# A change to a kernel

A Trainium2 kernel in raw Bass. Each change is traced through the code before it is run; then its result is given, and at the end why.

## The inputs

From the reference program:

~~~python
kernel_name = 'mk_hybrid_d1_jaxref_r8_a47c65'
~~~

The reference program's inputs, by name, type and shape:

~~~text
L0_attn_a_hidden_states: float32 [2, 512, 256]
L0_attn_a_w_qkv: float32 [768, 256]
L0_attn_a_b_qkv: float32 [768]
L0_attn_a_w_out: float32 [256, 256]
L0_attn_a_b_out: float32 [256]
L0_attn_b_q_kernel: float32 [16, 256, 128]
L0_attn_b_kv_kernel: float32 [2, 8, 256, 128]
L0_attn_b_out_kernel: float32 [16, 128, 256]
L0_attn_b_q_norm_scale: float32 [128]
L0_attn_b_k_norm_scale: float32 [128]
L0_ffn_wg_router: float32 [32, 256]
L0_ffn_w_gate: float32 [32, 256, 176]
L0_ffn_w_up: float32 [32, 256, 176]
L0_ffn_w_down: float32 [32, 176, 256]
L0_ffn_ws_gate: float32 [256, 352]
L0_ffn_ws_up: float32 [256, 352]
L0_ffn_ws_down: float32 [352, 256]
~~~

## The kernel

This version passes the check below. Parts that the changes do not touch are left out, as marked.

~~~python
from contextlib import ExitStack
import concourse.bass as bass
import numpy as np
from concourse import mybir
ALU = mybir.AluOpType
ACT = mybir.ActivationFunctionType
F32 = mybir.dt.float32
F32R = mybir.dt.float32r
BF16 = mybir.dt.bfloat16
I32 = mybir.dt.int32
U16 = mybir.dt.uint16
U32 = mybir.dt.uint32
X = mybir.AxisListType.X
P = 128
D = 256
DC = D // P
TOK = 1024
TILES = TOK // P
BATCHES = 2
BT = TILES // BATCHES
SEQ = BT * P
E = 32
TOP_K = 6
F_EXP = 176
F_SH = 352
CAP = 2 * (TOK * TOP_K // E)
SLOTS = E * CAP
ST = 2
MAIN = ST * P
assert CAP == MAIN + P
MOST_FULL = min(E, (TOK * TOP_K) // (MAIN + 1))
ROW = 296
# ... lines 33 to 35 left out
ROUNDS = (MOST_FULL + 7) // 8
F_HALF = F_EXP // 2
GU = 2 * F_EXP
F_TAIL = P // 2
F_MAIN = F_EXP - F_TAIL
assert F_HALF < F_MAIN <= P and F_TAIL < F_MAIN
RING = 3
OUTS = 4
# ... lines 44 to 51 left out
HD = 128
# ... lines 53 to 56 left out
CH = 4
# ... lines 58 to 73 left out
    def __init__(self, engine, sem, base=0):
        self.engine, self.sem, self.base, self.n = engine, sem, base, 0
# ... lines 76 to 80 left out
def program(nc, x_in, w_qkv_a, b_qkv_a, w_out_a, b_out_a, w_qkv_b, w_out_b, q_scale, k_scale, w_router,
            w_shared, w_gate_up, w_down, identity_in, before_in, rope_in, mask_in, slot_rows, expert_out, out):
    with ExitStack() as ctx:
        token_rows = nc.dram_tensor("token_rows", (SLOTS, ROW), F32, kind="Internal").ap()
# ... lines 85 to 91 left out
        x_tok = sb("x_tok", [P, TILES, D])
# ... lines 93 to 99 left out
        before = sb("before", [P, 2, P], BF16)
# ... lines 101 to 118 left out
        pool_turn = sb("pool_turn", [P, 1])
        top = sb("top", [P, TILES, 8])
        over = sb("over", [P, OVER])
# ... lines 122 to 143 left out
        assert at <= OVER
# ... lines 145 to 150 left out
        qkT, at = part(at, 2 * DC, SEQ)
        v_a, at = part(at, BT, D)
        p_a, at = part(at, 2, SEQ)
        pT_a, at = part(at, BT, SEQ)
        ctxT, at = part(at, DC, SEQ)
        b_out_sb, at = part(at, D)
        at = 9728
        route, at = part(at, 6, TILES, E)
        gated, at = part(at, 2, SEQ)
        hid, at = part(at, 2, SEQ)
        yT, at = part(at, DC, TOK)
        rows_out = yT.rearrange("p c n -> p (c n)").rearrange("p (k m d) -> p k m d", k=OUTS, m=ST)
        odd_sums = yT.rearrange("p c n -> p (c n)").rearrange("p (i d) -> p i d", i=TILES)
        rows_in, at = part(at, 2, ST, ROW)
        third_raw, at = part(at, DC * GU + 2 * D)
        gates, at = part(at, E + 1, ST)
# ... lines 167 to 173 stand in the diff
        zeros = over[:, OVER - ZERO:OVER]
        picked = sb("picked", [P, TILES, E], BF16)
        expert_ids = sb("expert_ids", [P, E])
        fuller = sb("fuller", [P, 2, E])
        full_top = sb("full_top", [P, 8 * ROUNDS])
        full_ids = sb("full_ids", [P, 8 * ROUNDS], I32)
        full_count = sb("full_count", [P, 1], I32)
        top_ids = sb("top_ids", [P, TILES, 8], U32)
        slot_ids = sb("slot_ids", [P, TILES, TOP_K], U32)
        row_ids = sb("row_ids", [P, E + 1, ST], U32)
        unfilled = sb("unfilled", [P, E, ST + 1])
        third_id = sb("third_id", [P, 1], U32)
        slot_of = sb("slot_of", [P, ST + 1])
        bank = [ctx.enter_context(nc.psum_tensor(f"bank{k}", [P, 512], F32)) for k in range(8)]
# ... lines 188 to 200 left out
        sums_loaded = [sem(f"sums_loaded{b}") for b in range(BATCHES)]
        def phase(prefix, names):
            return {n: sem(f"{prefix}_{n}") for n in names.split()}
# ... lines 204 to 223 left out
        def split(t, n):
            return t.rearrange("p (c n) -> p c n", c=n)
# ... lines 226 to 243 left out
        def normalising(steps, first, ready, place=BT, n=BT):
            tiles = [x_tok[:, bass.ds(first + i, 1), :].rearrange("p o d -> p (o d)") for i in range(n)]
# ... lines 246 to 254 left out
            for i in range(n):
                yield nc.vector.tensor_scalar(xn[:, place + i, 0:D], tiles[i], mean_var[:, i, 0:1],
                                              row_rstd[:, 0, i:i + 1], ALU.subtract, ALU.mult).then_inc(ready, 1)
# ... lines 258 to 285 left out
        (we_hi, we_lo), at = places(2, at, DC * GU)
# ... lines 287 to 300 left out
        def natural(weights):
            by_half = weights[:, 0:DC * GU].rearrange("p (c k n) -> p c k n", c=DC, k=2)
            return by_half[:, :, :, 0:F_MAIN], by_half[:, :, :, F_MAIN:F_EXP]
        def sorted_parts(weights):
            return [t.rearrange("p (c k n) -> p c k n", c=DC, k=2)
                    for t in (weights[:, 0:2 * DC * F_MAIN], weights[:, 2 * DC * F_MAIN:DC * GU])]
        def down_pieces(w, of):
            more = F_MAIN - F_HALF
            return ((w[0:F_HALF, 0:D], of[:, 0:D]), (w[F_HALF:F_MAIN, 0:D], of[0:more, D:2 * D]),
                    (w[0:F_TAIL, D:2 * D], of[more:F_HALF, D:2 * D]))
        def shared_loads(sp, s, first=0, end=SHT):
            for j in range(first, end):
                if j >= 2:
                    sp.wait_ge(s["whi"], j - 1)
                    sp.wait_ge(s["wlo"], j - 1)
                sp.dma_start(raw[:, j % 2, 0:SW], w_shared[j]).then_inc((s["raw0"], s["raw1"])[j % 2], 16)
        rows_of = token_rows.rearrange("(e r) d -> e r d", r=CAP)
        def expert_traffic(sp, layer, sums):
# ... lines 319 to 323 left out
            def gate_up(e):
                if e >= RING:
                    sp.wait_ge(s["ewlo"], e - RING + 1)
                elif e < 2:
                    sp.wait_ge(s["wlo"], e + 2)
                sp.dma_start(weights_in[e % RING][:, 0:DC * GU], w_gate_up[e]).then_inc(gus[e % RING], 16)
            def down(e):
                if e >= RING:
                    sp.wait_ge(s["dn_mm"], e - RING + 1)
                elif e == RING - 1:
                    sp.wait_ge(s["zeroed"], 1)
                w = weights_in[e % RING][:, DC * GU:]
                for to, of in down_pieces(w, w_down[e]):
                    sp.dma_start(to, of).then_inc(dns[e % RING], 16)
            def rows(e):
                if e >= 2:
                    sp.wait_ge(s["t_mm"], e - 1)
                    sp.wait_ge(s["taken"], e - 1)
                sp.dma_start(rows_in[:, e % 2].rearrange("p m d -> p (m d)"), row_view[e]).then_inc(ins[e % 2], 16)
            for e in range(2):
                gate_up(e)
                down(e)
            if layer == 0:
                sp.wait_ge(cleared, CLEARED)
            gate_up(2)
            down(2)
            sp.wait_ge(sent, 16 * TILES * TOP_K * (layer + 1))
# ... lines 351 to 353 left out
            sp.dma_start(sums[0][0:TOK, :].rearrange("(i p) d -> p i d", p=P), x_tok[:, :, :]) \
                .then_inc(x_stored, 16)
            for e in range(2, 4):
                rows(e)
                gate_up(e + 1)
            for e in range(4, E + 1):
                if e < E:
                    rows(e)
                if e + 1 < E:
                    gate_up(e + 1)
                if e > 4:
# ... lines 365 to 376 stand in the diff
            sp.dma_start(x_tok[:, 0:BT, :], xv[0]).then_inc(x_loaded, 16)
            sp.dma_start(identity[:, :], identity_in).then_inc(x_loaded, 16)
            sp.dma_start(w_raw_a[:, :, :], w_qkv_a.rearrange("(c p) n -> p c n", p=P)).then_inc(wa_loaded, 16)
            sp.dma_start(b_qkv_sb[:, :], b_qkv_a).then_inc(wa_loaded, 16)
            sp.dma_start(x_tok[:, BT:TILES, :], xv[1]).then_inc(const_loaded, 16)
            sp.dma_start(w_out_a_sb[:, :, :], w_out_a.rearrange("(c p) n -> p c n", p=P)) \
                .then_inc(wo_a_loaded, 16)
            sp.dma_start(b_out_sb, b_out_a.partition_broadcast(P)).then_inc(wo_a_loaded, 16)
            sp.dma_start(before[:, :, :].bitcast(U16), before_in).then_inc(const_loaded, 16)
# ... lines 386 to 392 left out
            none = zeros[:, 0:TOK * D // P]
            for _, odd in (sums_0, sums_1):
                sp.dma_start(odd[0:TOK, :].rearrange("(p m) d -> p (m d)", p=P), none).then_inc(cleared, 16)
            sp.dma_start(w_out_b_sb[:, :, :], w_out_b.rearrange("n p d -> p n d")).then_inc(wb_loaded, 16)
            shared_loads(sp, f[0], end=2)
            sp.wait_ge(a["x"], 2 * BATCHES)
# ... lines 399 to 409 left out
            sp.wait_ge(f[1]["routed"], PLACES)
# ... lines 411 to 414 left out
            for b in range(BATCHES):
                sp.wait_ge(x_summed, BATCHES + b + 1)
                sp.dma_start(out[b * SEQ:(b + 1) * SEQ, :].rearrange("(i p) d -> p i d", p=P),
                             x_tok[:, BT * b:BT * (b + 1), :]).then_inc(x_stored, 16)
            sp.wait_ge(x_stored, 16 * (2 + BATCHES))
        def attention_a_pe(pe):
            pe.wait_ge(x_loaded, 32)
            with pe.Fori(0, BATCHES) as b:
                pe.wait_ge(a["xn"], BT * b + BT)
                transpose_batch(a["xnT"])
                pe.wait_ge(a["whi"], 1)
# ... lines 426 to 476 left out
        def count_earlier(pe, s, k):
            first, n = s.groups[k]
            pe.wait_ge(s["routed"], PICKS + PLACES * k)
            for i in range(first, first + n):
                to = s.counts_in[k][:, (i - first) * E:(i - first + 1) * E]
# ... lines 482 to 489 left out
        def logits_by_token(pe, s, k):
            first, n = s.groups[k]
# ... lines 492 to 497 left out
        def turn_pair(pe, s, k):
            first, n = s.groups[k]
            to = bank[k + 1]
# ... lines 501 to 505 left out
        def route_pe(pe, s, first_xn):
            pe.wait_ge(const_loaded, 64)
            pe.wait_ge(a["wlo"], 2)
            for hb in range(BATCHES):
                if hb == 0:
                    pe.wait_ge(first_xn, BT * (BATCHES + 1))
# ... lines 512 to 532 left out
        def ffn_pe(pe, layer):
# ... lines 534 to 536 left out
            def up(j, h):
                u = 2 * j + h
                tok = slice(h * SEQ, (h + 1) * SEQ)
                if h == 0:
                    pe.wait_ge(s["whi"], j + 1)
                    pe.wait_ge(s["wlo"], j + 1)
                if u == 1 and layer == 0:
                    pe.wait_ge(s["routed"], LOGITS + PLACES)
# ... lines 545 to 580 left out
            for u in range(1, 2 * SHT):
                up(u // 2, u % 2)
                if layer and u == 2:
                    pe.wait_ge(s["routed"], LOGITS + 2 * PLACES)
# ... lines 585 to 598 left out
            def turn_rows(e):
                pe.wait_ge((s["in0"], s["in1"])[e % 2], 16 * (e // 2) + 16)
                if e < 2:
                    pe.wait_ge(s["x"], TILES // 2)
                else:
                    pe.wait_ge(s["tlo"], e - 1)
                for c in range(DC):
                    for m in range(ST):
                        last = nc.tensor.transpose(bank[e % 2][:, c * MAIN + m * P:c * MAIN + (m + 1) * P],
                                                   rows_in[:, e % 2, m, c * P:(c + 1) * P], identity[:, :])
                last.then_inc(s["t_mm"], 1)
            def hidden_part(out, par, part, n):
                for c in range(DC):
                    x = slice(c * MAIN, c * MAIN + n)
                    last = matmul3(out, stationary(we_hi[:, par], c, part), stationary(we_lo[:, par], c, part),
                                   xe_hi[:, par, x], xe_lo[:, par, x], c == 0, c == DC - 1)
                return last
            def gate_up(e):
                par = e % 2
                pe.wait_ge(s["whi"], e + SHT + 1)
                pe.wait_ge(s["ewlo"], e + 1)
                pe.wait_ge(s["thi"], e + 1)
                pe.wait_ge(s["tlo"], e + 1)
                if e >= 2:
                    pe.wait_ge(s["h"], e - 1)
                hidden_part(bank[2 + par][0:F_MAIN, 0:MAIN], par, 0, MAIN)
                hidden_part(bank[2 + par][:, MAIN:2 * MAIN], par, 2, MAIN).then_inc(s["eg_mm"], 1)
                hidden_part(bank[4 + par][0:F_MAIN, 0:MAIN], par, 1, MAIN).then_inc(s["eu_mm"], 1)
            def down_rows(e):
                par = e % 2
                w = weights_in[e % RING][:, DC * GU:]
                pe.wait_ge((s["dn0"], s["dn1"], s["dn2"])[e % RING], 48 * (e // RING) + 48)
                if e == 0:
                    pe.wait_ge(s["zeroed"], 2)
                pe.wait_ge(s["h"], e + 1)
                if e >= 2:
                    pe.wait_ge(s["copied"], ST * (e - 1))
                for m in range(ST):
                    of = slice(m * D, (m + 1) * D)
                    x = slice(m * P, (m + 1) * P)
                    nc.tensor.matmul(bank[6 + par][:, of], h_sb[0:F_MAIN, par, x], w[0:F_MAIN, 0:D], start=True, stop=False)
                    x = slice(MAIN + m * P, MAIN + (m + 1) * P)
                    last = nc.tensor.matmul(bank[6 + par][:, of], h_sb[0:F_MAIN, par, x], w[0:F_MAIN, D:2 * D],
                                            start=False, stop=True)
# ... lines 643 to 654 stand in the diff
                for c in range(DC):
# ... lines 656 to 680 stand in the diff
            pe.wait_ge(bb["wlo"], 2 * DC)
            pe.wait_ge(wb_loaded, 32)
            def batch_transposes(b):
                pe.wait_ge(bb["xn"], BT * b + BT)
                if b:
                    pe.wait_ge(bb["v"], K_CHUNKS * BT * b)
                transpose_batch(bb["xnT"])
            s = f[1]
            def turn_first():
                pe.wait_ge(bb["xn"], BT * (BATCHES + 1))
# ... lines 691 to 709 left out
            def project(t, c):
                n = CHUNKS * t + c
                if t == TILES - 1:
                    if c < DC:
                        pe.wait_ge(s["turned"], c + 1)
                    elif c == 2:
                        pe.wait_ge(s["routed"], LOGITS)
# ... lines 717 to 733 left out
            def transposed(t, m):
# ... lines 735 to 744 left out
                last.then_inc(bb["t_mm"], 1)
# ... lines 746 to 796 left out
            for t in range(TILES):
                more = t + 1 < TILES
# ... lines 799 to 843 left out
        def attention_a_act(act):
            act.wait_ge(wa_loaded, 32)
            nc.scalar.activation(wa_hi, w_raw_a, ACT.Copy).then_inc(a["whi"], 1)
            act.wait_ge(const_loaded, 64)
            nc.scalar.activation(wr_hi[:, :, :], w_raw_router, ACT.Copy).then_inc(a["whi"], 1)
            with act.Fori(0, BATCHES) as b:
                for c in range(DC):
                    act.wait_ge(a["xnT"], DC * b + c + 1)
                    nc.scalar.activation(xT_hi[:, c, 0:SEQ], bank[c][:, :], ACT.Copy).then_inc(a["xhi"], 1)
# ... lines 853 to 856 left out
                def exponentials(q):
# ... lines 858 to 860 left out
                    nc.scalar.activation(p_a[:, q % 2, :], bank[SCORE_BANKS[q]][:, :], ACT.Exp, bias=nb[:, q, 0:1],
                                         scale=1.0 / 16.0, accum_out=lsum[:, q, 0:1]).then_inc(a["exp"], 1)
                def copy_probs(q):
                    act.wait_ge(a["pt_mm"], BT * b + q + 1)
                    nc.scalar.activation(pT_a[:, :, q * P:(q + 1) * P], split(bank[2 + q % 2][:, :], BT),
                                         ACT.Copy).then_inc(a["pt"], 1)
# ... lines 867 to 875 left out
        def shared_weights_act(act, s, j):
# ... lines 877 to 879 left out
            nc.scalar.activation(wf_hi[:, j % 2, :], raw[:, j % 2, 0:SW], ACT.Copy).then_inc(s["whi"], 1)
        def route_exponentials(act, s, k):
            act.wait_ge(s["routed"], LOGITS + PLACES * k)
            nc.scalar.activation(s.routes[k][:, 1], s.routes[k][:, 0], ACT.Exp).then_inc(routed_exp, 1)
        def round_pair(act, s, k):
            first, n = s.groups[k]
# ... lines 886 to 888 left out
        def ffn_act(act, layer):
            s = f[layer]
            def split_tokens(hb):
# ... lines 892 to 896 left out
                nc.scalar.activation(hid[:, hb, :], bank[6 + hb][:, :], ACT.Copy).then_inc(s["logitT"], 1)
# ... lines 898 to 906 left out
            for u in range(2 * SHT):
# ... lines 908 to 911 left out
                nc.scalar.activation(gated[:, h, :], bank[4 + 3 * h][:, :], ACT.Silu).then_inc(s["silu"], 1)
# ... lines 913 to 917 left out
                nc.scalar.activation(h_hi[:, h, :], hid[:, h, :], ACT.Copy).then_inc(s["hhi"], 1)
# ... lines 919 to 922 left out
            for h in range(2):
                act.wait_ge(s["d_mm"], s.earlier["d_mm"] + 2 * (SHT - 1) + h + 1)
                nc.scalar.activation(yT[:, 0, h * SEQ:(h + 1) * SEQ], bank[2 * h][:, :], ACT.Copy) \
                    .then_inc(s["y0"], 1)
            def split_gate_up(e):
                act.wait_ge((s["gu0"], s["gu1"], s["gu2"])[e % RING], 16 * (e // RING) + 16)
                if e >= 2:
                    act.wait_ge(s["eu_mm"], e - 1)
                for to, of in zip(sorted_parts(we_hi[:, e % 2]), natural(weights_in[e % RING])):
                    last = nc.scalar.activation(to, of, ACT.Copy)
                last.then_inc(s["whi"], 1)
            def split_rows(e):
                act.wait_ge(s["t_mm"], e + 1)
                if e >= 2:
                    act.wait_ge(s["eu_mm"], e - 1)
                nc.scalar.activation(xe_hi[:, e % 2, :], bank[e % 2][:, :], ACT.Copy).then_inc(s["thi"], 1)
            def silu(e):
                act.wait_ge(s["eg_mm"], e + 1)
                if e == 0:
                    act.wait_ge(x_stored, 16 * (layer + 1))
                if e >= 2:
                    act.wait_ge(s["h"], e - 1)
                nc.scalar.activation(gate_sb[:, e % 2, :], bank[2 + e % 2][:, :], ACT.Silu).then_inc(s["gate"], 1)
            def copy_result(e):
                par = e % 2
                act.wait_ge(s["dn_mm"], e + 1)
                act.wait_ge(s["taken"], e + 1)
                if e >= OUTS:
                    act.wait_ge((s["out0"], s["out1"])[par], 16 * ST * ((e - OUTS) // 2 + 1))
# ... lines 952 to 957 stand in the diff
            split_rows(1)
# ... lines 959 to 970 stand in the diff
                for to, of in zip(sorted_parts(we_hi[:, 0]), natural(landed)):
                    last = nc.scalar.activation(to, of, ACT.Copy)
                last.then_inc(s["whi"], 1)
            def more_rows(j):
                act.wait_ge(s["t_mm"], j + (E + 1))
                both = split(xe_hi[:, 0, :], DC)
                nc.scalar.activation(both[:, :, 0:P], split(bank[0][:, :], DC)[:, :, 0:P], ACT.Copy) \
                    .then_inc(s["thi"], 1)
            def more_down(j):
# ... lines 980 to 1010 stand in the diff
            w_raw = split(w_raw_b, DC)
            for c in range(DC):
                nc.scalar.activation(halves[:, 0, c * WB:(c + 1) * WB], w_raw[:, c, 0:WB], ACT.Copy) \
                    .then_inc(bb["whi"], 1)
                nc.scalar.activation(wb(0, c, CHUNKS - 1), w_raw[:, c, WB:QKV_B], ACT.Copy).then_inc(bb["whi"], 1)
            KQ = K_CHUNKS + Q_CHUNKS
            def round_rows(b):
                for c in range(DC):
                    act.wait_ge(bb["xnT"], DC * b + c + 1)
                    nc.scalar.activation(xT_hi[:, c, 0:SEQ], bank[c][:, :], ACT.Copy).then_inc(bb["xhi"], 1)
            def square(t, c):
                act.wait_ge(bb["proj"], CHUNKS * t + c + 1)
                src = bank[c % 2][:, :]
                if c < KQ:
# ... lines 1025 to 1027 left out
                    for h in range(CH):
                        of = slice(h * HD, (h + 1) * HD)
# ... lines 1030 to 1032 left out
                else:
                    k = (c - KQ) * CH * HD
                    nc.scalar.activation(v_b[:, t % 3, k:k + CH * HD], src, ACT.Copy).then_inc(bb["v"], 1)
            def copy_transposed(t, m):
                c = T_ORDER[m]
                act.wait_ge(bb["t_mm"], KQ * t + m + 1)
# ... lines 1039 to 1042 left out
                nc.scalar.activation(dst, split(bank[2][:, :], CH), ACT.Copy).then_inc(bb["t"], 1)
            def exponentials(t, g):
# ... lines 1045 to 1049 left out
                for h in range(2):
                    last = nc.scalar.activation(p_b[:, n % 2, h, keys], s_b[:, n % 2, h, keys], ACT.Exp,
                                                bias=nb[:, n % 4, h:h + 1],
                                                scale=rqs[:, t % 2, 2 * g + h:2 * g + h + 1],
                                                accum_out=lsum[:, n % 4, h:h + 1])
                last.then_inc(bb["exp"], 1)
            def copy_probs(t, g):
# ... lines 1057 to 1061 left out
                nc.scalar.activation(pT_b[:, n % 2, k, :], split(bank[3][:, :], 2)[:, k, :],
                                     ACT.Copy).then_inc(bb["pt"], 1)
            def copy_encoded(t, g):
# ... lines 1065 to 1067 left out
                nc.scalar.activation(encT[:, 2 * g:2 * g + 2, :], split(bank[7][:, 0:D], 2),
                                     ACT.Copy).then_inc(bb["e"], 1)
# ... lines 1070 to 1076 left out
            for t in range(TILES):
                more = t + 1 < TILES
                for g in range(NKV):
                    if g == 0 and more and (t + 1) % BT == 0:
                        round_rows((t + 1) // BT)
                    if g == 0 and t == TILES - 2:
                        for c in range(DC):
                            act.wait_ge(s["xnT"], c + 1)
                            nc.scalar.activation(early_xT[:, c, :], bank[c][:, :], ACT.Copy).then_inc(s["turned"], 1)
# ... lines 1086 to 1122 left out
        def attention_a_dve(dve):
            dve.wait_ge(x_loaded, 32)
            normalise(Steps(dve, a["step"]), 0, a["xn"])
            dve.wait_ge(a["whi"], 1)
            nc.vector.tensor_tensor(wa_lo, w_raw_a, wa_hi.bitcast(F32), ALU.subtract).then_inc(a["wlo"], 1)
            dve.wait_ge(const_loaded, 64)
            dve.wait_ge(a["whi"], 2)
            nc.vector.tensor_tensor(wr_lo[:, :, :], w_raw_router, wr_hi[:, :, :].bitcast(F32), ALU.subtract) \
                .then_inc(a["wlo"], 1)
            with dve.Fori(0, BATCHES) as b:
# ... lines 1133 to 1160 left out
                for k in range(2):
                    dve.wait_ge(a["o_mm"], 2 * b + k + 1)
                    xt = x_tok[:, bass.ds(BT * b + 2 * k, 2), :]
                    nc.vector.tensor_tensor(xt, xt, split(bank[6 + k][:, :], 2), ALU.add).then_inc(a["x"], 1)
                assert steps.n == STEPS_A, steps.n
        def add_sums(dve, layer, b):
            dve.wait_ge(sums_loaded[b], 32 * (layer + 1))
            xt = x_tok[:, BT * b:BT * (b + 1), :]
            nc.vector.tensor_tensor(xt, xt, odd_sums[:, BT * b:BT * (b + 1), :], ALU.add).then_inc(x_summed, 1)
        def shared_weights_dve(s, j):
            nc.vector.wait_ge(s["whi"], j + 1)
            nc.vector.tensor_tensor(wf_lo[:, j % 2, :], raw[:, j % 2, 0:SW],
                                    wf_hi[:, j % 2, :].bitcast(F32), ALU.subtract).then_inc(s["wlo"], 1)
        def rest_of_pair(dve, s, k):
            first, n = s.groups[k]
# ... lines 1176 to 1179 left out
        def choosing(dve, s, steps, k):
            first, n = s.groups[k]
            tiles = range(first, first + n)
# ... lines 1183 to 1187 left out
            yield nc.vector.tensor_tensor(r[:, 0], s.logits_in[k], spread(small[:, 0, of], E), ALU.subtract) \
                .then_inc(s["routed"], 1)
# ... lines 1190 to 1212 left out
            yield nc.vector.tensor_tensor(picked[:, of, :], r[:, 3], r[:, 4], ALU.add).then_inc(s["routed"], 1)
# ... lines 1214 to 1223 left out
            yield nc.vector.tensor_tensor(xn[:, place:place + n, D:ID], r[:, 2], spread(small[:, 2, of], E),
                                          ALU.mult).then_inc(s["routed"], 1)
        def placing(dve, s, steps, k):
            first, n = s.groups[k]
# ... lines 1228 to 1234 left out
            yield nc.vector.tensor_tensor(r[:, 5], before_me, r[:, 4], ALU.add).then_inc(s["counted"], 1)
# ... lines 1236 to 1245 left out
            yield nc.vector.scalar_tensor_tensor(slot_ids[:, of, :], slots, -1.0, nowhere, ALU.add, ALU.add) \
                .then_inc(s["routed"], 1)
# ... lines 1248 to 1250 left out
        def ffn_dve(dve, layer, between=None):
# ... lines 1252 to 1276 left out
            if layer == 0:
                split_tokens(0)
                dve.wait_ge(a["x"], 2 * BATCHES)
# ... lines 1280 to 1330 left out
            nc.vector.memset(turn[:, :], 0.0).then_inc(s["routed"], 1)
# ... lines 1332 to 1340 left out
            for k in range(TILES // 2):
                dve.wait_ge(s["yt_mm"], s.earlier["yt_mm"] + k + 1)
                xt = x_tok[:, 2 * k:2 * k + 2, :]
                nc.vector.tensor_tensor(xt, xt, split(bank[4 + k][:, :], 2), ALU.add).then_inc(s["x"], 1)
            def split_rows(e):
                if e >= 2:
                    dve.wait_ge(s["eu_mm"], e - 1)
# ... lines 1348 to 1350 left out
            def take(e):
# ... lines 1352 to 1354 left out
                nc.vector.tensor_tensor(row_ids[:, e, :], rows_in[:, par, :, ID], unfilled[:, e, 0:ST],
                                        ALU.max).then_inc(s["taken"], 1)
            def hidden(e):
                par = e % 2
                dve.wait_ge(s["gate"], e + 1)
                dve.wait_ge(s["eu_mm"], e + 1)
                if e >= 2:
                    dve.wait_ge(s["dn_mm"], e - 1)
                if e == 0:
                    dve.wait_ge(s["zeroed"], 2)
                nc.vector.tensor_tensor(h_sb[0:F_MAIN, par, 0:MAIN], gate_sb[0:F_MAIN, par, 0:MAIN],
                                        bank[4 + par][0:F_MAIN, 0:MAIN], ALU.mult)
                nc.vector.tensor_tensor(h_sb[0:F_TAIL, par, MAIN:2 * MAIN], gate_sb[0:F_TAIL, par, MAIN:2 * MAIN],
                                        bank[2 + par][F_TAIL:P, MAIN:2 * MAIN], ALU.mult).then_inc(s["h"], 1)
            def split_gate_up(e):
                dve.wait_ge(s["whi"], e + SHT + 1)
                if e >= 2:
                    dve.wait_ge(s["eu_mm"], e - 1)
                for to, of, hi in zip(sorted_parts(we_lo[:, e % 2]), natural(weights_in[e % RING]),
                                      sorted_parts(we_hi[:, e % 2])):
                    last = nc.vector.tensor_tensor(to, of, hi.bitcast(F32), ALU.subtract)
                last.then_inc(s["ewlo"], 1)
            split_gate_up(0)
            split_gate_up(1)
            for e in range(2):
                split_rows(e)
                take(e)
            for e in range(E):
                hidden(e)
                if e + 2 < E:
# ... lines 1385 to 1391 stand in the diff
                    last = nc.vector.tensor_tensor(to, of, hi.bitcast(F32), ALU.subtract)
                last.then_inc(s["ewlo"], 1)
            def more_rows(j):
                dve.wait_ge(s["thi"], j + (E + 1))
# ... lines 1396 to 1424 stand in the diff
                add_sums(dve, layer, b)
        def split_weights_b(c):
            w_raw = split(w_raw_b, DC)
            nc.vector.wait_ge(bb["whi"], 2 * c + 2)
            part_hi = halves[:, 0, c * WB:(c + 1) * WB]
            nc.vector.tensor_tensor(halves[:, 1, c * WB:(c + 1) * WB], w_raw[:, c, 0:WB],
                                    part_hi.bitcast(F32), ALU.subtract).then_inc(bb["wlo"], 1)
            nc.vector.tensor_tensor(wb(1, c, CHUNKS - 1), w_raw[:, c, WB:QKV_B],
                                    wb(0, c, CHUNKS - 1).bitcast(F32), ALU.subtract).then_inc(bb["wlo"], 1)
# ... lines 1434 to 1436 left out
        def attention_b_dve(dve):
            s = f[1]
            KQ = K_CHUNKS + Q_CHUNKS
            dve.wait_ge(x_summed, BATCHES)
# ... lines 1441 to 1443 left out
            def rest_of_rows(b):
                for c in range(DC):
                    dve.wait_ge(bb["xhi"], DC * b + c + 1)
                    nc.vector.tensor_tensor(xT_lo[:, c, 0:SEQ], bank[c][:, :], xT_hi[:, c, 0:SEQ].bitcast(F32),
                                            ALU.subtract).then_inc(bb["xlo"], 1)
            def residual(t):
                dve.wait_ge(bb["o_mm"], NKV * (t + 1))
                xt = x_tok[:, t, :]
                nc.vector.tensor_tensor(xt, xt, bank[4][:, 0:D], ALU.add).then_inc(bb["x"], 1)
            def rotate(t, c, newton):
# ... lines 1454 to 1462 left out
                for half in range(2):
                    to = slice(half * HD // 2, (half + 1) * HD // 2)
# ... lines 1465 to 1470 left out
            def maximum(t, g, newton):
                n = NKV * t + g
                first = 0 if t % BT else P
# ... lines 1474 to 1536 left out
            for t in range(TILES):
                more = t + 1 < TILES
# ... lines 1539 to 1546 left out
                if t == TILES - 1:
                    dve.wait_ge(bb["x"], TILES - 2)
                    dve.wait_ge(bb["t_mm"], KQ * TILES)
# ... lines 1550 to 1608 left out
        def make_tables(pool):
            pool.wait_ge(rope_loaded, 16 * 7)
            pool.wait_ge(f[0]["hlo"], 2 * SHT)
            for k in range(4):
                nc.gpsimd.tensor_tensor(tables[:, k], rope_raw[:, k % 2],
                                        scales_raw[:, k, :].unsqueeze(1).to_broadcast([P, BT, HD]), ALU.mult) \
                    .then_inc(bb["tab"], 1)
        def ffn_pool(pool, layer, sums, between=None):
            s = f[layer]
            for g, (first, n) in enumerate(s.groups):
                if first + n == TILES:
                    if layer:
                        pool.wait_ge(bb["x"], TILES)
                    else:
                        pool.wait_ge(s["routed"], 1)
                    nc.gpsimd.memset(third_raw[:, DC * GU + D:], 0.0).then_inc(s["zeroed"], 1)
                pool.wait_ge(s["routed"], PLACES * (g + 1))
                for i in range(first, first + n):
                    for k in range(TOP_K):
                        nc.gpsimd.indirect_dma_start(
                            out=token_rows, out_offset=bass.IndirectOffsetOnAxis(ap=slot_ids[:, i, k:k + 1], axis=0),
                            in_=xn[:, xn_tile(i), :], in_offset=None, bounds_check=SLOTS - 1, oob_is_err=False) \
                            .then_inc(sent, 16)
            if between:
                between(pool)
            def add_rows(e):
                k, par = e // 2, e % 2
                outs = (s["out0"], s["out1"])[par]
                if k:
                    pool.wait_ge(outs, 16 * ST * k)
                for m in range(ST):
                    pool.wait_ge(s["copied"], ST * e + m + 1)
                    nc.gpsimd.indirect_dma_start(
                        out=sums[par], out_offset=bass.IndirectOffsetOnAxis(ap=row_ids[:, e, m:m + 1], axis=0),
# ... lines 1643 to 1696 stand in the diff
        def _(pool):
            nc.gpsimd.iota(expert_ids[:, :], pattern=[[1, E]], base=0, channel_multiplier=0,
                           allow_small_or_imprecise_dtypes=True).then_inc(made, 1)
            nc.gpsimd.memset(zeros, 0.0).then_inc(made, 1)
            nc.gpsimd.memset(raw[:, :, SW:], 0.0).then_inc(made, 1)
            for t, pattern, base, by in (
                    (slot_of[:, 0:ST], [[1, ST]], 0, ST), (slot_of[:, ST:ST + 1], [[1, 1]], MAIN, 1),
                    (xn[:, BT:TILES, ID], [[P, BT]], 0, 1), (xn[:, 0:BT, ID], [[P, BT]], SEQ, 1)):
                nc.gpsimd.iota(t, pattern=pattern, base=base, channel_multiplier=by,
# ... lines 1706 to 1708 left out
            with pool.Fori(0, BATCHES) as b:
                pool.wait_ge(a["xn"], BT * b + BT)
                xt = x_tok[:, bass.ds(BT * b, BT), :]
                nc.gpsimd.tensor_tensor(xt, xt, b_out_sb.unsqueeze(1).to_broadcast([P, BT, D]), ALU.add) \
# ... lines 1713 to 1716 left out
            for t in range(TILES):
                for c in range(KQ):
                    n = KQ * t + c
                    pool.wait_ge(bb["rotated"], n + 1)
                    if c >= 4:
                        pool.wait_ge(bb["t_mm"], KQ * t + T_ORDER.index(c - 2) + 1)
                    elif t:
                        last = c if c < K_CHUNKS else c + 2
                        pool.wait_ge(bb["t_mm"], KQ * (t - 1) + T_ORDER.index(last) + 1)
                    nc.gpsimd.tensor_tensor(roped[PLACE[c]], by_twos(rope_a[:, c % 2]), by_twos(rope_b[:, c % 2]),
                                            ALU.add).then_inc(bb["rot"], 1)
                    if c == K_CHUNKS:
                        pool.wait_ge(bb["rk"], t + 1)
                        pool.wait_ge(bb["rot"], n)
                        for k in range(K_CHUNKS):
                            scale = rk[:, t % 2, k * CH:(k + 1) * CH].rearrange("p (i h) -> p i h", i=2)
                            nc.gpsimd.tensor_tensor(roped[k], roped[k],
                                                    scale.unsqueeze(3).to_broadcast([P, 2, CH // 2, HD]),
                                                    ALU.mult).then_inc(bb["krot"], 1)
# ... lines 1736 to 1739 left out
    before = np.stack([np.triu(np.full((P, P), one), 1), np.full((P, P), one)], 1)
# ... lines 1741 to 1748 left out
def kernel(L0_attn_a_hidden_states, L0_attn_a_w_qkv, L0_attn_a_b_qkv, L0_attn_a_w_out, L0_attn_a_b_out,
# ... lines 1750 to 1766 left out
    w_gate_up = np.concatenate([arr(L0_ffn_w_gate), arr(L0_ffn_w_up)], 2)
    w_gate_up = w_gate_up.reshape(E, DC, P, GU).transpose(0, 2, 1, 3).reshape(E, P, DC * GU)
    w_down = arr(L0_ffn_w_down).reshape(E, 2, F_HALF, D).transpose(0, 2, 1, 3).reshape(E, F_HALF, 2 * D)
    identity, before, rope, mask = constants()
# ... lines 1771 to 1799 left out
~~~

## The check

Each version is built for the chip and then run in the instruction-level simulator with its race detector on. The run must end, and the outputs must be finite and agree with the reference within bounds. A version can fail by a data race, a semaphore race, a deadlock, NaN or inf, wrong values, a read of memory that it has not written, or a refusal by the build. The simulator fills memory that was never written with NaN and refuses most reads of bytes that still belong to an earlier tile.

## Change 1, to the kernel above

~~~diff
--- before.py
+++ after.py
@@ -167,7 +167,11 @@
         assert at <= OVER
         gate_h = x_tok[:, :, :].rearrange("p i d -> p (i d)").rearrange("p (k r n) -> p k r n", k=2, r=2)
         gate_sb, h_sb = gate_h[:, 0], gate_h[:, 1]
+        after_routes = route.rearrange("p r i e -> p (r i e)")
+        third_out, third_gate, third_h = (after_routes[:, k * D:(k + 1) * D] for k in range(3))
         weights_in = [raw[:, 1], raw[:, 0], third_raw]
+        landed = third_raw
+        assert (E - 3) % RING == 2 and (E - 2) % RING == 0 and (E - 2) % 2 == 0
         early_xT = raw[:, 0, 0:DC * SEQ].rearrange("p (c n) -> p c n", c=DC)
         early_route = raw[:, 1, 0:6 * BT * E].rearrange("p (r i e) -> p r i e", r=6, i=BT)
         middle_route = raw[:, 0, SW:SW + 6 * 2 * E].rearrange("p (r i e) -> p r i e", r=6, i=2)
@@ -365,12 +369,18 @@
                     down(e - 2)
             down(E - 1)
         def sums_back(sp, layer, sums):
+            s = f[layer]
+            def load(b, t, of):
+                sp.dma_start(t[:, BT * b:BT * (b + 1), :],
+                             of[b * SEQ:(b + 1) * SEQ, :].rearrange("(i p) d -> p i d", p=P)) \
+                    .then_inc(sums_loaded[b], 16)
+            sp.wait_ge(s["out0"], 16 * ST * (E // 2))
+            sp.wait_ge(s["out1"], 16 * ST * (E // 2))
+            for b in range(BATCHES):
+                load(b, odd_sums, sums[1])
             sp.wait_ge(all_added, layer + 1)
             for b in range(BATCHES):
-                tiles = slice(BT * b, BT * (b + 1))
-                for t, of in ((x_tok, sums[0]), (odd_sums, sums[1])):
-                    sp.dma_start(t[:, tiles, :], of[b * SEQ:(b + 1) * SEQ, :].rearrange("(i p) d -> p i d", p=P)) \
-                        .then_inc(sums_loaded[b], 16)
+                load(b, x_tok, sums[0])
         @block.sync
         def _(sp):
             xv = x_in.rearrange("(b i p) d -> b p i d", b=BATCHES, p=P)
@@ -643,12 +653,6 @@
                 last.then_inc(s["dn_mm"], 1)
             turn_rows(0)
             turn_rows(1)
-            for e in range(E):
-                gate_up(e)
-                if e + 2 < E:
-                    turn_rows(e + 2)
-                if e:
-                    down_rows(e - 1)
             def turn_more(j):
                 pe.wait_ge(s["more"], 80 * j + 80)
                 pe.wait_ge(s["tlo"], j + E)
@@ -656,25 +660,35 @@
                     last = nc.tensor.transpose(bank[0][:, c * MAIN:c * MAIN + P],
                                                rows_in[:, 0, 0, c * P:(c + 1) * P], identity[:, :])
                 last.then_inc(s["t_mm"], 1)
-            turn_more(0)
-            down_rows(E - 1)
-            count = pe.value_load(full_count[0:1, 0:1], min_val=1, max_val=MOST_FULL)
-            with pe.Fori(0, count) as j:
+            def gate_up_more(j):
                 pe.wait_ge(s["whi"], j + (E + SHT + 1))
                 pe.wait_ge(s["ewlo"], j + (E + 1))
                 pe.wait_ge(s["tlo"], j + (E + 1))
-                pe.wait_ge(s["h"], j + E)
                 hidden_part(bank[2][0:F_MAIN, 0:P], 0, 0, P)
                 hidden_part(bank[2][:, MAIN:MAIN + P], 0, 2, P).then_inc(s["eg_mm"], 1)
                 hidden_part(bank[4][0:F_MAIN, 0:P], 0, 1, P).then_inc(s["eu_mm"], 1)
-                turn_more(j + 1)
+            def down_more(j):
                 pe.wait_ge(s["dcopy"], j + 1)
                 pe.wait_ge(s["h"], j + (E + 1))
                 pe.wait_ge(s["copied"], j + ST * E)
                 w = weights_in[0][:, DC * GU:]
-                nc.tensor.matmul(bank[6][:, 0:D], h_sb[0:F_MAIN, 0, 0:P], w[0:F_MAIN, 0:D], start=True, stop=False)
-                nc.tensor.matmul(bank[6][:, 0:D], h_sb[0:F_MAIN, 0, MAIN:MAIN + P], w[0:F_MAIN, D:2 * D],
+                nc.tensor.matmul(bank[6][:, 0:D], third_h[0:F_MAIN, 0:P], w[0:F_MAIN, 0:D], start=True, stop=False)
+                nc.tensor.matmul(bank[6][:, 0:D], third_h[0:F_MAIN, P:2 * P], w[0:F_MAIN, D:2 * D],
                                  start=False, stop=True).then_inc(s["dn_mm"], 1)
+            for e in range(E):
+                gate_up(e)
+                if e + 2 < E:
+                    turn_rows(e + 2)
+                if e:
+                    down_rows(e - 1)
+            turn_more(0)
+            down_rows(E - 1)
+            gate_up_more(0)
+            count = pe.value_load(full_count[0:1, 0:1], min_val=1, max_val=MOST_FULL)
+            with pe.Fori(0, count) as j:
+                down_more(j)
+                turn_more(j + 1)
+                gate_up_more(j + 1)
         def attention_b_pe(pe):
             KQ = K_CHUNKS + Q_CHUNKS
             pe.wait_ge(bb["whi"], 2 * DC)
@@ -952,6 +966,15 @@
                 for m in range(ST):
                     nc.scalar.activation(rows_out[:, e % OUTS, m, :], bank[6 + par][:, m * D:(m + 1) * D], ACT.Copy,
                                          scale=gates[:, e, m:m + 1]).then_inc(s["copied"], 1)
+            def third(j):
+                e = act.value_load(full_ids[0:1, bass.ds(j, 1)], min_val=0, max_val=E - 1)
+                act.dma_start(landed[:, 0:DC * GU], w_gate_up[bass.ds(e, 1)].rearrange("o p n -> p (o n)")) \
+                    .then_inc(s["more"], 16)
+                act.dma_start(rows_in[:, 0, 0, :], rows_of[bass.ds(e, 1), MAIN:CAP, :].rearrange("o p d -> p (o d)")) \
+                    .then_inc(s["more"], 16)
+                w = landed[:, DC * GU:]
+                for to, of in down_pieces(w, w_down[bass.ds(e, 1)].rearrange("o p n -> p (o n)")):
+                    act.dma_start(to, of).then_inc(s["more"], 16)
             split_gate_up(0)
             split_gate_up(1)
             split_rows(0)
@@ -959,12 +982,16 @@
             for e in range(E):
                 if e >= 2:
                     copy_result(e - 2)
+                if e == E - 1:
+                    act.wait_ge(s["routed"], s.full)
+                    act.wait_ge(s["ewlo"], E - 2)
+                    act.wait_ge(s["t_mm"], E - 1)
+                    act.wait_ge(s["taken"], E - 1)
+                    third(0)
                 silu(e)
                 if e + 2 < E:
                     split_gate_up(e + 2)
                     split_rows(e + 2)
-            landed = weights_in[(E - 3) % RING]
-            assert (E - 3) % RING == 2 and (E - 2) % RING == 0
             def more_gate_up(j):
                 act.wait_ge(s["more"], 80 * j + 80)
                 act.wait_ge(s["eu_mm"], j + (E - 1))
@@ -980,31 +1007,36 @@
                 act.wait_ge(s["dn_mm"], j + (E - 1))
                 nc.scalar.activation(weights_in[0][0:F_MAIN, DC * GU:], landed[0:F_MAIN, DC * GU:], ACT.Copy) \
                     .then_inc(s["dcopy"], 1)
+            def silu_more(j):
+                act.wait_ge(s["eg_mm"], j + (E + 1))
+                act.wait_ge(s["h"], j + E)
+                nc.scalar.activation(split(third_gate, 2), split(bank[2][:, :], 2)[:, :, 0:P], ACT.Silu) \
+                    .then_inc(s["gate"], 1)
             copy_result(E - 2)
             more_gate_up(0)
             more_rows(0)
             more_down(0)
             copy_result(E - 1)
+            silu_more(0)
             count = act.value_load(full_count[0:1, 0:1], min_val=1, max_val=MOST_FULL)
             with act.Fori(0, count) as j:
-                act.wait_ge(s["eg_mm"], j + (E + 1))
-                nc.scalar.activation(split(gate_sb[:, 0, :], 2)[:, :, 0:P], split(bank[2][:, :], 2)[:, :, 0:P],
-                                     ACT.Silu).then_inc(s["gate"], 1)
-                act.wait_ge(s["more"], 80 * j + 160)
-                act.wait_ge(s["eu_mm"], j + (E + 1))
-                for to, of in zip(sorted_parts(we_hi[:, 0]), natural(landed)):
-                    last = nc.scalar.activation(to, of, ACT.Copy)
-                last.then_inc(s["whi"], 1)
-                more_rows(j + 1)
+                act.wait_ge(s["ewlo"], j + (E + 1))
+                act.wait_ge(s["dcopy"], j + 1)
+                act.wait_ge(s["t_mm"], j + (E + 1))
+                act.wait_ge(s["taken"], j + (E + 1))
+                third(j + 1)
                 act.wait_ge(s["dn_mm"], j + (E + 1))
                 act.wait_ge(s["taken"], j + (E + 1))
-                act.wait_ge(s["out0"], 16 * j + 16 * ST * (E // 2))
-                nc.scalar.activation(rows_out[:, 0, 0, :], bank[6][:, 0:D], ACT.Copy, scale=gates[:, E, 0:1]) \
+                act.wait_ge(s["out0"], 16 * j + 16 * ST * (E // 2 - 1))
+                nc.scalar.activation(third_out, bank[6][:, 0:D], ACT.Copy, scale=gates[:, E, 0:1]) \
                     .then_inc(s["copied"], 1)
-                nc.scalar.activation(weights_in[0][0:F_MAIN, DC * GU:], landed[0:F_MAIN, DC * GU:], ACT.Copy) \
-                    .then_inc(s["dcopy"], 1)
+                more_gate_up(j + 1)
+                more_rows(j + 1)
+                more_down(j + 1)
+                silu_more(j + 1)
             act.wait_ge(s["ewlo"], count + (E + 1))
             act.wait_ge(s["tlo"], count + (E + 1))
+            act.wait_ge(s["eu_mm"], count + (E + 1))
             nc.scalar.activation(pause[:, :], expert_ids[:, 0:1], ACT.Copy)
         def attention_b_act(act):
             act.wait_ge(wb_loaded, 32)
@@ -1385,7 +1417,6 @@
                     split_gate_up(e + 2)
                     split_rows(e + 2)
                     take(e + 2)
-            landed = weights_in[(E - 3) % RING]
             def more_gate_up(j):
                 dve.wait_ge(s["whi"], j + (E + SHT + 1))
                 for to, of, hi in zip(sorted_parts(we_lo[:, 0]), natural(landed), sorted_parts(we_hi[:, 0])):
@@ -1396,29 +1427,33 @@
                 nc.vector.tensor_tensor(split(xe_lo[:, 0, :], DC)[:, :, 0:P], split(bank[0][:, :], DC)[:, :, 0:P],
                                         split(xe_hi[:, 0, :].bitcast(F32), DC)[:, :, 0:P],
                                         ALU.subtract).then_inc(s["tlo"], 1)
-            def take_more(j, first=False):
-                dve.wait_ge(s["more"], 80 * j + 80)
-                if not first:
-                    dve.wait_ge(s["ids"], 3 * j)
+            def take_more(j):
                 e = dve.value_load(full_ids[0:1, bass.ds(j, 1)], min_val=0, max_val=E - 1)
                 nc.vector.tensor_copy(gates[:, E, 0:1], rows_in[:, 0, 0, bass.ds(D + e, 1)])
                 nc.vector.tensor_tensor(third_id[:, :], rows_in[:, 0, 0, ID:ID + 1],
                                         unfilled[:, bass.ds(e, 1), ST], ALU.max).then_inc(s["taken"], 1)
-            dve.wait_ge(s["ewlo"], E)
+            def hidden_more(j):
+                dve.wait_ge(s["gate"], j + (E + 1))
+                dve.wait_ge(s["eu_mm"], j + (E + 1))
+                nc.vector.tensor_tensor(third_h[0:F_MAIN, 0:P], third_gate[0:F_MAIN, 0:P], bank[4][0:F_MAIN, 0:P],
+                                        ALU.mult)
+                nc.vector.tensor_tensor(third_h[0:F_TAIL, P:2 * P], third_gate[0:F_TAIL, P:2 * P],
+                                        bank[2][F_TAIL:P, MAIN:MAIN + P], ALU.mult).then_inc(s["h"], 1)
             more_gate_up(0)
             more_rows(0)
-            take_more(0, first=True)
+            dve.wait_ge(s["more"], 80)
+            take_more(0)
+            hidden_more(0)
             count = dve.value_load(full_count[0:1, 0:1], min_val=1, max_val=MOST_FULL)
             with dve.Fori(0, count) as j:
-                dve.wait_ge(s["gate"], j + (E + 1))
-                dve.wait_ge(s["eu_mm"], j + (E + 1))
-                nc.vector.tensor_tensor(h_sb[0:F_MAIN, 0, 0:P], gate_sb[0:F_MAIN, 0, 0:P], bank[4][0:F_MAIN, 0:P],
-                                        ALU.mult)
-                nc.vector.tensor_tensor(h_sb[0:F_TAIL, 0, MAIN:MAIN + P], gate_sb[0:F_TAIL, 0, MAIN:MAIN + P],
-                                        bank[2][F_TAIL:P, MAIN:MAIN + P], ALU.mult).then_inc(s["h"], 1)
                 more_gate_up(j + 1)
                 more_rows(j + 1)
+                dve.wait_ge(s["more"], 80 * j + 160)
+                dve.wait_ge(s["copied"], j + (ST * E + 1))
+                dve.wait_ge(s["ids"], 2 * j + 1)
                 take_more(j + 1)
+                dve.wait_ge(s["dn_mm"], j + (E + 1))
+                hidden_more(j + 1)
             for c in range(DC if between else 0):
                 between(c)
             for b in range(BATCHES):
@@ -1643,54 +1678,28 @@
                         in_=rows_out[:, e % OUTS, m, :], in_offset=None, bounds_check=TOK - 1, oob_is_err=False,
                         compute_op=ALU.add).then_inc(outs, 16)
             pool.wait_ge(x_stored, 16 * (layer + 1))
+            nc.gpsimd.memset(third_h[:, P:2 * P], 0.0)
             nc.gpsimd.memset(h_sb[:, :, MAIN:2 * MAIN], 0.0).then_inc(s["zeroed"], 1)
-            def load_more(j, first=False):
-                e = pool.value_load(full_ids[0:1, bass.ds(j, 1)], min_val=0, max_val=E - 1)
-                if first:
-                    pool.wait_ge(s["ewlo"], E - 2)
-                    pool.wait_ge(s["dn_mm"], E - 2)
-                    pool.wait_ge(s["t_mm"], E - 1)
-                    pool.wait_ge(s["taken"], E - 1)
-                else:
-                    pool.wait_ge(s["ewlo"], j + E)
-                    pool.wait_ge(s["dcopy"], j)
-                    pool.wait_ge(s["t_mm"], j + E)
-                    pool.wait_ge(s["taken"], j + E)
-                    pool.wait_ge(s["ids"], 3 * j - 2)
-                nc.gpsimd.tensor_tensor(pool_turn[:, :], expert_ids[:, 0:1], expert_ids[:, 0:1], ALU.add) \
-                    .then_inc(s["ids"], 1)
-                landed = weights_in[(E - 3) % RING]
-                pool.dma_start(landed[:, 0:DC * GU],
-                               w_gate_up[bass.ds(e, 1)].rearrange("o p n -> p (o n)")).then_inc(s["more"], 16)
-                w = landed[:, DC * GU:]
-                for to, of in down_pieces(w, w_down[bass.ds(e, 1)].rearrange("o p n -> p (o n)")):
-                    pool.dma_start(to, of).then_inc(s["more"], 16)
-                pool.dma_start(rows_in[:, 0, 0, :], rows_of[bass.ds(e, 1), MAIN:CAP, :]
-                               .rearrange("o p d -> p (o d)")).then_inc(s["more"], 16)
             pool.wait_ge(s["routed"], s.full)
-            for e in range(E - 2):
-                add_rows(e)
-            load_more(0, first=True)
-            for e in range(E - 2, E):
+            for e in range(E):
                 add_rows(e)
             count = pool.value_load(full_count[0:1, 0:1], min_val=1, max_val=MOST_FULL)
             with pool.Fori(0, count) as j:
-                load_more(j + 1)
-                pool.wait_ge(s["copied"], j + (ST * E + 1))
+                pool.wait_ge(s["taken"], j + (E + 1))
                 pool.wait_ge(s["out0"], 16 * j + 16 * ST * (E // 2))
                 nc.gpsimd.tensor_tensor(row_ids[:, E, 0:1], third_id[:, :], expert_ids[:, 0:1].bitcast(U32), ALU.add) \
                     .then_inc(s["ids"], 1)
-                pool.wait_ge(s["ids"], 3 * j + 3)
+                pool.wait_ge(s["ids"], 2 * j + 1)
+                pool.wait_ge(s["copied"], j + (ST * E + 1))
                 nc.gpsimd.tensor_tensor(pool_turn[:, :], expert_ids[:, 0:1], expert_ids[:, 0:1], ALU.add) \
                     .then_inc(s["ids"], 1)
                 nc.gpsimd.indirect_dma_start(
                     out=sums[0], out_offset=bass.IndirectOffsetOnAxis(ap=row_ids[:, E, 0:1], axis=0),
-                    in_=rows_out[:, 0, 0, :], in_offset=None, bounds_check=TOK - 1, oob_is_err=False,
+                    in_=third_out, in_offset=None, bounds_check=TOK - 1, oob_is_err=False,
                     compute_op=ALU.add).then_inc(s["out0"], 16)
-            pool.wait_ge(s["more"], 80 * count + 80)
             pool.wait_ge(s["out0"], 16 * count + 16 * ST * (E // 2))
             pool.wait_ge(s["out1"], 16 * ST * (E // 2))
-            pool.wait_ge(s["ids"], 3 * count + 1)
+            pool.wait_ge(s["ids"], 2 * count)
             nc.gpsimd.tensor_tensor(pool_turn[:, :], expert_ids[:, 0:1], expert_ids[:, 0:1],
                                     ALU.add).then_inc(all_added, 1)
         @block.gpsimd
~~~

### Trace

1. The diff, in order.
 - Names: `third_out`, `third_gate`, `third_h` become columns 0:256, 256:512 and 512:768 of `route`; `landed = third_raw`.
 - `sums_back`: `odd_sums` loads after `out0`, `out1` reach 512; `x_tok` loads after `all_added`.
 - PE: `gate_up_more`, `down_more`; banks 0, 2, 4, 6; one `gate_up_more(0)` ahead of the loop.
 - ACT: `third(j)` issues the five loads on `more`; `silu_more`; the `third_out` copy with a new `out0` wait; a final `eu_mm` wait.
 - DVE: `hidden_more`, new waits in front of `take_more`.
 - Pool: loads removed, `third_h` memset, `ids` now 2 per trip.

2. Shapes. `route` is 6*8*32 = 1536 columns, so 768 fit. `third_gate` split in 2 gives [P,2,128], which matches `split(bank[2][:, :], 2)[:, :, 0:P]`. MOST_FULL = min(32, 6144//257) = 23, ROUNDS = 3, so `full_ids` has 24 columns and index `count` ≤ 23 is inside. The memset of `third_h` is SBUF only, legal for Pool. Both multiplies in `hidden_more` take one PSUM input.

3. Is `route` free at the memset of `third_h[:, P:2 * P]`? Pool has waited `x_stored`, which SP increments only after `sent` is complete, and each send followed `routed` >= PLACES*(g+1). Choosing and placing are therefore over. Whether the work up to `s.full` touches `route` is in left-out lines. DVE's later write is behind `zeroed` >= 2, carried by the next Pool memset; each Q7 core does its share of the first memset before its share of the second.

4. `sums_back`. `odd_sums` shares bytes with `rows_out`. Main experts give `out0` 16 experts * 2 * 16 = 512, and likewise `out1`. The first extra add comes after Pool's own `out0` >= 512, so 512 means the main scatters have landed. `third_out` is outside `yT`. `sums_loaded[b]` still reaches 32 per layer. Closed.

5. `third(0)` at e = 31. `copy_result(29)` has just waited `dn_mm` >= 30, so expert 29's down half of `third_raw` is read; 29 % 3 = 2. `ewlo` >= 30 covers DVE's `split_gate_up(29)`. `t_mm` >= 31 and `taken` >= 31 cover expert 30 in `rows_in[:, 0]`. Could these waits hang? `take(30)` is in DVE trip 28 and `turn_rows(30)` in PE trip 28, neither needing `silu(31)`. `down_rows(29)` is in PE trip 30 and needs h 30 and copied 56, both ready. No cycle. The loads are one gate/up, one row and three down pieces: 80, as the waits say. They cast nothing, so ACT may issue them.

6. `third(1)` in trip 0 waits `ewlo` 33, `dcopy` 1, `t_mm` 33, `taken` 33. Those are DVE `more_gate_up(0)`, ACT `more_down(0)`, PE `turn_more(0)` and `take_more(0)`. Every reader of `landed`, and every waiter on `more` >= 80, has passed. Closed.

7. PE. `gate_up_more(0)` lost its `h` wait, but `down_rows(31)` before it waits `h` >= 32, past the readers of banks 2 and 4. In the loop, `down_more(j)` waits `h` >= j+33 before `gate_up_more(j+1)`. `more_gate_up(1)` on ACT waits only `eu_mm` >= 32, while the last reader of `we_hi[:, 0]` posts 33; the ACT wait `dn_mm` >= 33 in the same trip closes it, since PE matmuls complete in program order.

8. Progress of trip 0. PE `down_more(0)` needs `h` 33, from `silu_more(0)` then `hidden_more(0)`. ACT copies `third_out`; PE `turn_more(1)` needs `more` 160, issued at the top of ACT's trip. DVE `take_more(1)` needs `copied` 65 and `ids` 1. Pool gives `ids` 1 after `taken` 33 and `out0` 512. No hang. `ids` ends at 2*count, as the last wait says. `gates[:, E, 0:1]` and `third_id` are protected by `copied` 65+j and `ids` 2j+1. `third_gate` is protected by `h` >= j+32, `third_h` by `dn_mm` >= j+33.

9. `third_out` is a single buffer. Pool's scatter j reads it, `in_=third_out ... .then_inc(s["out0"], 16)`; its end is `out0` = 512 + 16(j+1). ACT rewrites it after `act.wait_ge(s["out0"], 16 * j + 16 * ST * (E // 2 - 1))`, that is 480 + 16j. Trip 0: 480, with no earlier extra scatter, harmless. Trip 1: the wait is 496, but scatter 0 ends at 528. Main traffic alone gives 512, so the wait passes while scatter 0 may still be reading.

10. Does another chain close step 9? ACT trip 1 also waits `taken` >= 34. `take_more(1)` waited `ids` >= 1, which Pool posts before issuing scatter 0. `dn_mm` >= 34 needs `copied` 65, posted by ACT itself, plus `h` and `dcopy`. None carries 528. For trip j+1 in general, the `ids` chain proves scatter j-1 complete, one short of scatter j. A middle trip, j = 5: wait 560, known through the chain 576, needed 592. The last trip lacks the same 32 against its requirement. The Trainium skill's DMA page says that only the full completion increment of that DMA tells that it is finished, so issue order gives nothing here.

11. The condition on step 9 is a second trip, `count` >= 2. `full_count` depends on how many experts hold more than 256 rows; the data are not printed. The loop's pipelining across trips fits a count above 1 but does not prove it. With `count` = 1 the hazard never arises.

12. End of the stage. ACT waits `ewlo`, `tlo` and `eu_mm` at count + 33, then starts writing `halves`. Nothing there waits for the last scatter from `third_out` or for `hidden_more(count)`. Whether `halves` covers `route` is in left-out lines, so this stays undecided.

13. Weighing. Slots, counts and progress hold. The one fault on printed lines is the unordered ACT write of `third_out` against the previous scatter's read, from the second trip on. The forecast is a data race there; the main route to a pass is an input with at most one overfull expert.

Verdict before the run: it fails with a data race (chance of passing: 30 in 100).

### Result

The version failed with a data race.

~~~text
RaceCondition: Single-core race (core 0)
WRITE(over) without proper synchronization with prior op READ(over) that updates f1_out0 to 528, but this WRITE only waited on f1_out0 >= 512. The prior op is SDMA packets on SWDGE queue 0 (qPoolDynamic) engines 0,1,2,3,4,5,6,7,8,9,10,11,12,13,14,15 (#225 on engine 0).
Prior Instruction I-12857 :  PL DMACopy out=[dt.float32@sums_even_set:[[256, 1024], [1, 256]]] in=[dt.float32@over_set+9728:[[21504, 128], [1, 256]], dt.uint32@row_ids_set+64:[[66, 128], [1, 1]], R[Pool_val_1023_12855]] queue=qPoolDynamic mode=Copy oob_is_err=False cce_op=AluOpType.add single_packet=False ant_dge_precooked=False  update:S[f1_out0]+=16
Current Instruction I-8163 : ACT Activation wait:S[f1_out0]>=R[Activation_tmp_8160] out=[dt.float32@over_set+9728:[[21504, 128], [1, 256]]] in=[dt.float32@bank6_set:[[512, 128], [1, 256]], 0, dt.float32@over_set+17824:[[21504, 128], [1, 1]], 0] func=ActivationFunctionType.Copy  update:S[f1_copied]++1
~~~

## Trying a fix

Steps 9 and 10 found it. The message's prior read is scatter 0 in layer 1, ending at `f1_out0` 528; the write into `third_out` is trip 1. Its own wait is 496, and the `ids` chain carries 512, the value reported. The wait must count 528.

~~~diff
--- before.py
+++ after.py
@@ -1028,5 +1028,5 @@
                 act.wait_ge(s["dn_mm"], j + (E + 1))
                 act.wait_ge(s["taken"], j + (E + 1))
-                act.wait_ge(s["out0"], 16 * j + 16 * ST * (E // 2 - 1))
+                act.wait_ge(s["out0"], 16 * j + 16 * ST * (E // 2))
                 nc.scalar.activation(third_out, bank[6][:, 0:D], ACT.Copy, scale=gates[:, E, 0:1]) \
                     .then_inc(s["copied"], 1)
~~~

ACT trip j now waits for 512 + 16j, which is the completion of scatter j-1, the last reader of `third_out`. Trip 0 needs only the main scatters, whose `copied` counts are already posted. Scatter j follows `copied` 65 + j, hence follows this wait, so no cycle or uncounted early increment arises. Layer 0 and the way into layer 1 ran clean before the message. A later fault in layer 1's remaining trips remains possible. Chance of passing: 88 in 100.

The patched version passed the check.

The run confirms that counting the previous scatter closes the race, with no deadlock or later fault behind it; the patched version was not run on a chip. The patch cures the fault. It gives up overlap: in trip 0 the copy now waits for all the even main scatters, 512 instead of 480, though no extra scatter has read `third_out` yet. The rest of the change stays.

## Why change 1 failed

The deciding rule is that a compute engine may rewrite a DMA's source only after that DMA is known complete, here by its completion count, waited for directly or through a chain of waits. The DMA page of the Trainium skill says that only the full increment proves the DMA finished. Before the change, `act.wait_ge(s["out0"], 16 * j + 16 * ST * (E // 2))` protected the reused rows. A chip has no other ordering here either, so a scatter could add the next expert's rows; that harm was not run.

The trace in hindsight. The forecast was right, and by the real cause: steps 9 and 10 are the deciding steps, and they hold on a recount, trip 5 included. The result settles step 11: an extra scatter was followed by a conflicting write, so `count` was at least 2 there. Steps 3 and 12 rested partly on left-out lines. The patched version keeps the lines of step 12 and ran clean in the simulator, which does not settle the chip.

To carry over. When a change moves a DMA's source to a new buffer and alters the wait that guards its reuse, compute the semaphore value at which the previous reader ends and compare it with that wait on the second trip. Then check whether any other wait chain carries that value.
